# A change to a kernel

A Trainium2 kernel in raw Bass. Each change is traced through the code before it is run; then its result is given, and at the end why.

## The inputs

From the reference program:

~~~python
kernel_name = 'mk_gnn_resnorm_d4_gnn_r8_0bc39b'
~~~

The reference program's inputs, by name, type and shape:

~~~text
x: float32 [12500, 128]
src: int32 [200000]
dst: int32 [200000]
edge_type_4: int32 [200000]
edge_weight: float32 [200000]
edge_weight1: float32 [200000, 1]
L0_gnn_W: float32 [128, 128]
L0_gnn_b: float32 [128]
L1_gnn_W_res: float32 [128, 128]
L1_gnn_W_msg: float32 [257, 128]
L1_gnn_b_msg: float32 [128]
L1_gnn_W_upd: float32 [256, 128]
L1_gnn_b_upd: float32 [128]
L2_gnn_Wq: float32 [128, 128]
L2_gnn_bq: float32 [128]
L2_gnn_Wk: float32 [128, 128]
L2_gnn_bk: float32 [128]
L2_gnn_Wv: float32 [128, 128]
L2_gnn_bv: float32 [128]
L2_gnn_Wr: float32 [128, 128]
L2_gnn_br: float32 [128]
L3_gnn_weight: float32 [5, 128, 128]
L3_gnn_bias: float32 [5, 128]
~~~

## The kernel

This version passes the check below. Parts that the changes do not touch are left out, as marked.

~~~python
from contextlib import ExitStack
import concourse.bass as bass
import numpy as np
from concourse import mybir
F32, BF16, I32, U32 = mybir.dt.float32, mybir.dt.bfloat16, mybir.dt.int32, mybir.dt.uint32
ALU, ACT, AX = mybir.AluOpType, mybir.ActivationFunctionType, mybir.AxisListType
P = 128
D = 128
N, E = 12500, 200000
QUAD = 4
QE = QUAD * P
TILES = 16
QUADS = TILES // QUAD
GE = TILES * P
GROUPS = -(-E // GE)
EP = GROUPS * GE
NT = EP // P
NB = -(-N // P)
NP = NB * P
STEP = 7
STEPS = NB // STEP
# ... lines 22 to 28 stand in the diff
def made(n):
    return n + 1
def free(n):
    return n - 1
def landed(k, dmas):
    return 16 * dmas * (k + 1)
def landed_before(k, dmas):
    return 16 * dmas * k
def any_yet(count):
    return not isinstance(count, int) or count > 0
# ... lines 39 to 71 left out
        for stage, lead in stages:
# ... lines 73 to 88 left out
        for stage, lag in stages:
# ... lines 90 to 103 left out
def pool_wait(pool, sem, value):
    pool.wait_ge(sem, value)
    pool.nop(nofuse=True)
class Memory:
# ... lines 108 to 110 left out
    def sb(self, name, shape, dt=F32):
        return self.ctx.enter_context(self.nc.sbuf_tensor(f"{self.phase}_{name}", shape, dt))
    def ps(self, name, shape):
        return self.ctx.enter_context(self.nc.psum_tensor(f"{self.phase}_{name}_psum", shape, F32))
    def sem(self, name):
        self.sems.append(self.nc.alloc_semaphore(name=f"{self.phase}_{name}"))
        return self.sems[-1]
# ... lines 118 to 123 left out
def edge_row(v, after, row, edge, part, part2):
# ... lines 125 to 128 left out
    after(v.tensor_tensor(row, part, part2, ALU.bitwise_or))
def by_step(flat, n):
    return flat.rearrange("(b p) f -> p b f", p=P)[:, bass.ds(n * STEP, STEP), :]
def row_to_all(row, n):
    return row[0:1, bass.ds(n * GE, GE)].broadcast_to([P, GE])
def prologue(nc, a, t, keep):
    with ExitStack() as ctx:
        m = Memory(nc, ctx, "pro")
        cur, prev, src = m.sb("cur", [GROUPS, GE], I32), m.sb("prev", [GROUPS, GE], I32), m.sb("src", [GROUPS, GE], I32)
        place, inside = m.sb("place", [GROUPS, GE]), m.sb("inside", [GROUPS, GE])
        same, far, seed = m.sb("same", [GROUPS, GE], BF16), m.sb("far", [GROUPS, GE], BF16), m.sb("seed", [GROUPS, GE], BF16)
# ... lines 140 to 146 stand in the diff
        tile_ix = m.sb("tileix", [P, FB], U32)
        stage = m.sb("stage", [P, 2, FSTEP], U32)
        rows = m.sb("rows", [P, 2, FSTEP, P], I32)
        junk2 = m.sb("junk2", [P, P])
        rs_next = m.sb("rsnext", [P, NB])
# ... lines 152 to 159 stand in the diff
        block = ctx.enter_context(nc.Block())
        ROWS_READY = 3
# ... lines 162 to 170 stand in the diff
            sp.dma_start(inside[:, :], a["inside"]).then_inc(edges_in, 16)
            sp.dma_start(src[:, :], a["src_flat"].rearrange("(g e) -> g e", e=GE)).then_inc(more_in, 16)
            sp.dma_start(typ[:, :], a["typ_pt"]).then_inc(more_in, 16)
            sp.dma_start(keep.src_ix[:, :], a["src_pt"].bitcast(U32)).then_inc(more_in, 16)
            sp.wait_ge(rows_ready, ROWS_READY)
            sp.dma_start(t["same"].rearrange("o (g e) -> (o g) e", e=GE), same[:, :]).then_inc(stored, 16)
            sp.dma_start(t["far"].rearrange("o (g e) -> (o g) e", e=GE), far[:, :]).then_inc(stored, 16)
            sp.dma_start(t["seed"].rearrange("o (g e) -> (o g) e", e=GE), seed[:, :]).then_inc(stored, 16)
            sp.dma_start(t["digits"].rearrange("d (g e) -> g d e", e=GE), digits[:, :, :]).then_inc(stored, 16)
            sp.wait_ge(counted, 1)
            with nc.allow_non_contiguous_dma("a node's number per partition"):
                sp.dma_start(t["rs"][0:FB * P].rearrange("(b p) -> p b", p=P), rs[:, :]).then_inc(rs_out, 16)
                sp.wait_ge(rs_out, 16)
                sp.dma_start(rs_next[:, :], t["rs"][1:1 + NP].rearrange("(b p) -> p b", p=P)).then_inc(rs_in, 16)
            sp.wait_ge(stored, 16 * 4)
# ... lines 186 to 199 stand in the diff
                pool_wait(pool, staged, made(n))
                for c in range(FSTEP):
                    pool.indirect_dma_start(out=rows[:, h, c, :], out_offset=None, in_=a["dst_tiles"][:, :], in_offset=bass.IndirectOffsetOnAxis(ap=stage[:, h, c:c + 1], axis=0)).then_inc(rows_in[h], 16)
            skewed(pool, FB // FSTEP, gather, lambda n, h, k: None)
        @block.vector
        def _(v):
            steps = 0
            def after(ins):
                nonlocal steps
                ins.then_inc(dve, 1)
# ... lines 210 to 215 stand in the diff
            after(v.tensor_scalar(starts[:, :], same[:, :], -1.0, 1.0, ALU.mult, ALU.add))
            after(v.tensor_tensor(starts[:, :], starts[:, :], place[:, :], ALU.mult))
            v.tensor_tensor_scan(seed[:, :], inside[:, :], starts[:, :], 0.0, ALU.mult, ALU.max).then_inc(rows_ready, 1)
            v.wait_ge(more_in, 16 * 3)
            after(v.tensor_scalar(digit[:, :], src[:, :], 7, None, ALU.logical_shift_right))
            after(v.tensor_copy(digits[:, 0, :], digit[:, :]))
# ... lines 222 to 236 stand in the diff
                for c in range(FSTEP):
                    counted_one = v.tensor_scalar(junk2[:, :], rows[:, h, c, :], nid[:, bass.ds(n * FSTEP + c, 1)], 0.0, ALU.is_lt, ALU.add, accum_out=within[:, bass.ds(n * FSTEP + c, 1)])
                    counted_one.then_inc(within_made, 1)
                    v.wait_ge(within_made, FSTEP * n + c + 1)
            skewed(v, FB // FSTEP, to_stage, count)
            v.scalar_tensor_tensor(rs[:, :], tile_of[:, :], float(P), within[:, :], ALU.mult, ALU.add).then_inc(counted, 1)
            v.wait_ge(rs_in, 16)
            v.wait_ge(counted, 1)
            after(v.tensor_tensor(keep.has[:, :], rs_next[:, :], rs[:, 0:NB], ALU.is_gt))
            after(v.tensor_scalar(edge[:, :], rs_next[:, :], -1.0, 0.0, ALU.add, ALU.max))
# ... lines 247 to 253 left out
def seed_tiles(nc, t, keep, phase):
    with ExitStack() as ctx:
        m = Memory(nc, ctx, phase)
        rows = m.sb("rows", [GROUPS, TILES, D])
        gathered, stored = m.sem("gathered"), m.sem("stored")
        block = ctx.enter_context(nc.Block())
        firsts = t["seeds"][0:EP, :].rearrange("(g p t) f -> g p t f", p=P, t=TILES)[:, 0, :, :]
        @block.gpsimd
        def _(pool):
            for c in range(TILES):
                pool.indirect_dma_start(out=rows[:, c, :], out_offset=None, in_=t["nodes"][:, :], in_offset=bass.IndirectOffsetOnAxis(ap=keep.first_ix[:, c:c + 1], axis=0)).then_inc(gathered, 16)
        @block.sync
        def _(sp):
            sp.wait_ge(gathered, 16 * TILES)
            sp.dma_start(firsts, rows[:, :, :]).then_inc(stored, 16)
            sp.wait_ge(stored, 16)
def node_phase(nc, a, t, keep, layer, out):
    ins = [["x"], ["x", "acc0", "acc1", "acc2", "acc3"], ["own", "upd"], ["own"], ["own"]][layer]
    cat = [D, 4 * D, 4 * D, 5 * D, 0][layer]
    own = [None, 2 * D, 3 * D, 4 * D, None][layer]
# ... lines 274 to 281 left out
    if layer in (2, 3, 4):
        ins = [f"own{layer - 1}" if x == "own" else x for x in ins]
    outs = [(f"own{layer}" if x == "own" else x, c, w) for x, c, w in outs]
    with ExitStack() as ctx:
        m = Memory(nc, ctx, f"node{layer}")
        xin = [m.sb(f"in_{x}", [P, 2, STEP, D]) for x in ins]
        xh = m.sb("xh", [P, 2, STEP, D])
        last_ix, seed_ix = m.sb("last_ix", [P, 2, STEP], U32), m.sb("seed_ix", [P, 2, STEP], U32)
        if got:
            res = m.sb("res", [P, 2, STEP, got])
            resT = m.sb("resT", [P, STEP * P])
        if norm:
            stats, mv = m.sb("stats", [P, STEP, 6]), m.sb("mv", [P, STEP, 2])
            dev, inv = m.sb("dev", [P, STEP]), m.sb("inv", [P, STEP])
# ... lines 296 to 301 stand in the diff
            w, bias = m.sb("w", [P, cat]), m.sb("bias", [P, cat])
            xT = m.sb("xT", [P, 2, STEP * P])
# ... lines 304 to 310 stand in the diff
        seeds_landed = [m.sem("seeds_landed0"), m.sem("seeds_landed1")]
        last_ix_made, seed_ix_made = m.sem("last_ix_made"), m.sem("seed_ix_made")
        xh_made, tr_made, xT_made = (m.sem(x) for x in ("xh_made", "tr_made", "xT_made"))
        mm_made, mm_used, dev_made, mv_made, dve = (m.sem(x) for x in ("mm_made", "mm_used", "dev_made", "mv_made", "dve"))
        pre_made, preT_made, upd_made, res_masked = (m.sem(x) for x in ("pre_made", "preT_made", "upd_made", "res_masked"))
        block = ctx.enter_context(nc.Block())
        n_out = len(outs) if outs else 1
        n_weights = (2 if cat else 0) + (layer == 2)
        @block.sync
        def _(sp):
            if cat:
                sp.dma_start(w[:, :], a[f"w{layer}"]).then_inc(weights_in, 16)
                sp.dma_start(bias[:, :], a[f"b{layer}"].rearrange("(o c) -> o c", o=1).broadcast_to([P, cat])).then_inc(weights_in, 16)
            if layer == 2:
                sp.dma_start(wupd[:, :], a["w_upd"]).then_inc(weights_in, 16)
            def load(n, h, k):
                if any_yet(free(n)):
                    sp.wait_ge(xh_made, free(n))
                for x, to in zip(ins, xin):
                    sp.dma_start(to[:, h, :, :], by_step(t[x], n)).then_inc(in_landed[h], 16)
            def store(n, h, k):
                if cat:
                    sp.wait_ge(mm_used, STEP * (n + 1))
                    for x, c, wd in outs:
                        sp.dma_start(by_step(t[x], n), res_out[:, h, :, c:c + wd]).then_inc(out_landed[h], 16)
# ... lines 336 to 342 left out
        def _(pool):
            table = {2: "sum1", 3: "sum2", 4: "max3"}.get(layer)
            def gather(n, h, k):
                pool_wait(pool, last_ix_made, made(n))
                if any_yet(free(n)):
                    pool_wait(pool, pre_made if layer == 2 else xh_made, free(n))
                for b in range(STEP):
                    pool.indirect_dma_start(out=res[:, h, b, :], out_offset=None, in_=t[table][:, :], in_offset=bass.IndirectOffsetOnAxis(ap=last_ix[:, h, b:b + 1], axis=0)).then_inc(res_landed[h], 16)
            def scatter(n, h, k):
                pool_wait(pool, seed_ix_made, made(n))
                pool_wait(pool, mm_used, STEP * (n + 1))
                for b in range(STEP):
                    pool.indirect_dma_start(out=t["seeds"][:, :], out_offset=bass.IndirectOffsetOnAxis(ap=seed_ix[:, h, b:b + 1], axis=0), in_=res_out[:, h, b, seeded:seeded + D], in_offset=None).then_inc(seeds_landed[h], 16)
            if got or seeded is not None:
                stepped(pool, ([(gather, 3)] if got else []) + ([(scatter, 0)] if seeded is not None else []))
            if seeded is not None:
                for h in range(2):
                    pool_wait(pool, seeds_landed[h], landed(STEPS // 2 - 1, STEP))
        @block.tensor
# ... lines 362 to 367 stand in the diff
                    pe.wait_ge(xT_made, free(n))
                for b in range(STEP):
                    mm = pe.transpose(tr_ps[:, b * P:(b + 1) * P], res[:, h, b, :], keep.ident[:, :])
                mm.then_inc(pre_made, 1)
                pe.wait_ge(preT_made, made(n))
                if any_yet(free(n)):
                    pe.wait_ge(xh_made, free(n))
                for b in range(STEP):
                    mm = pe.matmul(upd_ps[h][:, b * P:(b + 1) * P], resT[:, b * P:(b + 1) * P], wupd[:, :], start=True, stop=True)
                mm.then_inc(upd_made, 1)
            def turn(n, h, k):
                pe.wait_ge(xh_made, made(n))
                if any_yet(made(n - 1)):
                    pe.wait_ge(xT_made, made(n - 1))
                for b in range(STEP):
                    mm = pe.transpose(tr_ps[:, b * P:(b + 1) * P], xh[:, h, b, :], keep.ident[:, :])
                mm.then_inc(tr_made, 1)
            def multiply(n, h, k):
                pe.wait_ge(xT_made, made(n))
                for b in range(STEP):
                    if any_yet(STEP * n + b - 1):
# ... lines 389 to 400 stand in the diff
        @block.scalar
        def _(act):
            def last_indices(n, h, k):
                if any_yet(landed_before(k, STEP)):
                    act.wait_ge(res_landed[h], landed_before(k, STEP))
                act.copy(last_ix[:, h, :], keep.last_ix[:, bass.ds(n * STEP, STEP)]).then_inc(last_ix_made, 1)
            def seed_indices(n, h, k):
                if any_yet(landed_before(k, STEP)):
                    act.wait_ge(seeds_landed[h], landed_before(k, STEP))
                act.copy(seed_ix[:, h, :], keep.seed_ix[:, bass.ds(n * STEP, STEP)]).then_inc(seed_ix_made, 1)
# ... lines 411 to 414 left out
                act.copy(resT[:, :], tr_ps[:, 0:STEP * P]).then_inc(preT_made, 1)
            def root_and_copy(n, h, k):
                if norm:
                    act.wait_ge(mv_made, made(n))
                    act.activation(dev[:, :], mv[:, :, 1], ACT.Sqrt, bias=keep.eps[:, :]).then_inc(dev_made, 1)
                if cat:
                    act.wait_ge(tr_made, made(n))
# ... lines 422 to 433 stand in the diff
                nonlocal done
                ins.then_inc(dve, 1)
                done += 1
                v.wait_ge(dve, chain * n + done)
            def mask(n, h, k):
                v.wait_ge(res_landed[h], landed(k, STEP))
                return v.tensor_tensor(res[:, h, :, :], res[:, h, :, :], has_of(n).broadcast_to([P, STEP, D]), ALU.mult)
# ... lines 441 to 444 left out
            def normalise(n, h, k):
# ... lines 446 to 487 left out
                else:
                    if any_yet(landed_before(k, n_out)):
                        v.wait_ge(out_landed[h], landed_before(k, n_out))
# ... lines 491 to 494 left out
            def add_bias(n, h, k):
                if any_yet(landed_before(k, n_out)):
                    v.wait_ge(out_landed[h], landed_before(k, n_out))
                if seeded is not None:
                    if any_yet(landed_before(k, STEP)):
                        v.wait_ge(seeds_landed[h], landed_before(k, STEP))
                for b in range(STEP):
                    v.wait_ge(mm_made, STEP * n + b + 1)
                    v.tensor_tensor(res_out[:, h, b, :], mm_ps[(h * STEP + b) % 2][:, 0:cat], bias[:, :], ALU.add).then_inc(mm_used, 1)
# ... lines 504 to 507 left out
def edges_sum0(nc, a, t, keep):
    with ExitStack() as ctx:
        m = Memory(nc, ctx, "edge0")
        seeds, seed = m.sb("seeds", [P, 2, TILES, D]), m.sb("seed", [P, 2, GE], BF16)
# ... lines 512 to 520 left out
        consts_in, place_value_made = m.sem("consts_in"), m.sem("place_value_made")
        edges_in = [m.sem(f"edges_in{h}") for h in range(2)]
        spread_made, src_made, equal_made, masked_made, dup_made, row_made, weighted_made, sum_made, sums_made, ix_made, ix_step = (
            m.sem(x) for x in ("spread_made", "src_made", "equal_made", "masked_made", "dup_made", "row_made", "weighted_made", "sum_made",
                               "sums_made", "ix_made", "ix_step"))
        added = [m.sem(f"added{k}") for k in range(ACCS)]
        block = ctx.enter_context(nc.Block())
# ... lines 528 to 531 left out
        def _(sp):
            for to, of in ((lower, a["lower"]), (trash, a["trash"]), (place_value_in, a["place_value"])):
                sp.dma_start(to[:, :], of).then_inc(consts_in, 16)
            def load(n, h, k):
                if any_yet(QUADS * free(n)):
                    sp.wait_ge(weighted_made, QUADS * free(n))
                sp.dma_start(seed[:, h, :], row_to_all(t["seed"], n)).then_inc(edges_in[h], 16)
                sp.dma_start(digits[:, h, :], t["digits"][:, bass.ds(n * GE, GE)]).then_inc(edges_in[h], 16)
                sp.dma_start(w[:, h, :], a["w_pt"][:, bass.ds(n * TILES, TILES)]).then_inc(edges_in[h], 16)
            def load_seeds(n, h, k, j):
                if any_yet(QUADS * (n - 2) + j + 1):
                    sp.wait_ge(row_made, QUADS * (n - 2) + j + 1)
                sp.dma_start(seeds[:, h, j * QUAD:(j + 1) * QUAD, :].rearrange("p t f -> p (t f)"), by_group(t["seeds"][0:EP, :], n)[:, j * QUAD * D:(j + 1) * QUAD * D]).then_inc(edges_in[h], 16)
            pipelined(sp, [(load_seeds, 0), (at_group(load), 0)])
        @block.gpsimd
        def _(pool):
            def add(n, h, k, j):
                if j == 0:
                    pool_wait(pool, ix_made, made(n))
                pool_wait(pool, sums_made, QUADS * n + j + 1)
                for c in range(QUAD):
                    e = j * QUAD + c
                    if any_yet(16 * (PER_ACC * n + e // ACCS)):
                        pool_wait(pool, added[e % ACCS], 16 * (PER_ACC * n + e // ACCS))
                    pool.indirect_dma_start(out=t[f"acc{e % ACCS}"][:, :], out_offset=bass.IndirectOffsetOnAxis(ap=ix[:, h, e:e + 1], axis=0), in_=sums[:, h, e, :], in_offset=None, compute_op=ALU.add).then_inc(added[e % ACCS], 16)
            pipelined(pool, [(add, 0)])
            for k in range(ACCS):
                pool_wait(pool, added[k], 16 * PER_ACC * GROUPS)
        @block.tensor
        def _(pe):
            pe.wait_ge(place_value_made, 1)
            def spread_quad(n, h, k, j):
# ... lines 564 to 572 left out
                for c in range(QUAD):
                    e = j * QUAD + c
                    mm = pe.matmul(row_ps[j % 2][:, c * D:(c + 1) * D], spread[:, h, e * P:(e + 1) * P], seeds[:, h, e, :], start=True, stop=True)
                mm.then_inc(row_made, 1)
            def sum_quad(n, h, k, j):
# ... lines 578 to 582 left out
                for c in range(QUAD):
                    mm = pe.matmul(sum_ps[j % 2][:, c * D:(c + 1) * D], equal[:, j % 2, c, :], weighted[:, j % 2, c, :], start=True, stop=True)
# ... lines 585 to 587 left out
        def _(act):
# ... lines 589 to 607 left out
        def _(v):
# ... lines 609 to 616 left out
            def compare(n, h, k, j):
# ... lines 618 to 622 left out
                own = srcf[:, h, j * QUAD:(j + 1) * QUAD].unsqueeze(2).broadcast_to([P, QUAD, P])
# ... lines 624 to 649 left out
        self.rows = m.sb("rows", [P, 2, TILES, width])
        self.out = m.sb("out", [P, 2, TILES, out_width])
        self.ix_made = m.sem("ix_made")
        self.edges_in, self.stored = ([m.sem(f"{x}{h}") for h in range(2)] for x in ("edges_in", "stored"))
        self.rows_in = [[m.sem(f"rows_in{h}_{j}") for j in range(QUADS)] for h in range(2)]
# ... lines 655 to 672 left out
def edges_sum1(nc, a, t, keep):
    with ExitStack() as ctx:
        m = Memory(nc, ctx, "edge1")
        g = Gathered(m, D, D, 4)
        seeds, seed, same = m.sb("seeds", [P, 2, TILES, D]), m.sb("seed", [P, 2, GE], BF16), m.sb("same", [P, 2, GE], BF16)
# ... lines 678 to 681 left out
        consts_in = m.sem("consts_in")
        spread_made, pre_made, msg_made, run_made, turned, out_made, zeroed = (m.sem(x) for x in ("spread_made", "pre_made", "msg_made", "run_made", "turned", "out_made", "zeroed"))
        block = ctx.enter_context(nc.Block())
        @block.sync
        def _(sp):
            sp.dma_start(w_dist[:, :], a["w_dist"]).then_inc(consts_in, 16)
            def load(n, h, k):
                if any_yet(QUADS * free(n)):
                    sp.wait_ge(run_made, QUADS * free(n))
                sp.dma_start(seed[:, h, :], row_to_all(t["seed"], n)).then_inc(g.edges_in[h], 16)
                sp.dma_start(seeds[:, h, :, :].rearrange("p t f -> p (t f)"), by_group(t["seeds"][0:EP, :], n)).then_inc(g.edges_in[h], 16)
                sp.dma_start(same[:, h, :], row_to_all(t["same"], n)).then_inc(g.edges_in[h], 16)
                sp.dma_start(dist[:, h, :], a["ed_row"][:, bass.ds(n * GE, GE)]).then_inc(g.edges_in[h], 16)
            def store(n, h, k):
                sp.wait_ge(out_made, QUADS * made(n))
                sp.dma_start(by_group(t["sum1"], n), g.out[:, h, :, :].rearrange("p t f -> p (t f)")).then_inc(g.stored[h], 16)
            two_ahead(sp, GROUPS, load, store)
            for h in range(2):
                sp.wait_ge(g.stored[h], landed(GROUPS // 2 - 1, 1))
        @block.gpsimd
        def _(pool):
            g.gather(pool, t["a1"], pre_made)
        @block.tensor
        def _(pe):
            pe.wait_ge(consts_in, 16)
            def sum_quad(n, h, k, j):
# ... lines 708 to 711 left out
                ps = msg_ps[j % 2]
# ... lines 713 to 719 left out
                for c in range(QUAD):
                    mm = pe.matmul(ps[:, c * P:(c + 1) * P], g.rows[:, h, j * QUAD + c, :], keep.ident[:, :], start=False, stop=c == QUAD - 1)
                mm.then_inc(pre_made, 1)
            def turn_quad(n, h, k, j):
# ... lines 724 to 727 left out
                for c in range(QUAD):
                    mm = pe.transpose(turn_ps[j % 2][:, c * P:(c + 1) * P], run[:, j % 2, c * P:(c + 1) * P], keep.ident[:, :])
# ... lines 730 to 732 left out
        def _(act):
            def relu(n, h, k, j):
                q = QUADS * n + j
                act.wait_ge(pre_made, made(q))
                if any_yet(free(q)):
                    act.wait_ge(run_made, free(q))
                act.activation(msg[:, j % 2, :], msg_ps[j % 2][:, :], ACT.Relu).then_inc(msg_made, 1)
                g.next_indices(act, keep.src_ix, n, h, k, j)
            def copy_out(n, h, k, j):
                if j == 0 and any_yet(landed_before(k, 1)):
                    act.wait_ge(g.stored[h], landed_before(k, 1))
                act.wait_ge(turned, made(QUADS * n + j))
                act.copy(g.out[:, h, j * QUAD:(j + 1) * QUAD, :], turn_ps[j % 2][:, :].rearrange("p (c f) -> p c f", f=D)).then_inc(out_made, 1)
            g.first_indices(act, keep.src_ix)
            pipelined(act, [(relu, 0), (copy_out, 1)])
        @block.vector
        def _(v):
            v.memset(run[:, 1, QE - 1:QE], 0.0).then_inc(zeroed, 1)
            v.wait_ge(zeroed, 1)
            def spread_group(n, h, k):
                v.wait_ge(g.edges_in[h], landed(k, g.edge_dmas))
                if any_yet(QUADS * free(n)):
                    v.wait_ge(pre_made, QUADS * free(n))
                v.tensor_scalar(spread[:, h, :], seed[:, h, :], keep.iota[:, 0:1], None, ALU.is_equal).then_inc(spread_made, 1)
            def scan(n, h, k, j):
                q = QUADS * n + j
                v.wait_ge(msg_made, made(q))
                if any_yet(free(q)):
                    v.wait_ge(turned, free(q))
                if any_yet(q):
                    v.wait_ge(run_made, q)
                v.tensor_tensor_scan(run[:, j % 2, :], same[:, h, j * QE:(j + 1) * QE], msg[:, j % 2, :], run[:, (j - 1) % 2, QE - 1:QE], ALU.mult, ALU.add).then_inc(run_made, 1)
            pipelined(v, [(at_group(spread_group), -1), (scan, 0)])
def edges_max3(nc, a, t, keep):
    with ExitStack() as ctx:
# ... lines 768 to 771 left out
        turned_in, run_made, turned, out_made, zeroed = (m.sem(x) for x in ("turned_in", "run_made", "turned", "out_made", "zeroed"))
        block = ctx.enter_context(nc.Block())
        @block.sync
        def _(sp):
            def load(n, h, k):
                if any_yet(QUADS * free(n)):
                    sp.wait_ge(run_made, QUADS * free(n))
                sp.nop(nofuse=True)
                sp.dma_start(far[:, h, :], row_to_all(t["far"], n)).then_inc(g.edges_in[h], 16)
            def store(n, h, k):
                sp.wait_ge(out_made, QUADS * made(n))
                sp.dma_start(by_group(t["max3"], n), g.out[:, h, :, :].rearrange("p t f -> p (t f)")).then_inc(g.stored[h], 16)
            two_ahead(sp, GROUPS, load, store)
            for h in range(2):
                sp.wait_ge(g.stored[h], landed(GROUPS // 2 - 1, 1))
        @block.gpsimd
        def _(pool):
            g.gather(pool, t["rel"], turned_in)
        @block.tensor
        def _(pe):
            def turn_in(n, h, k, j):
# ... lines 793 to 796 left out
                for c in range(QUAD):
                    mm = pe.transpose(in_ps[j % 2][:, c * P:(c + 1) * P], g.rows[:, h, j * QUAD + c, :], keep.ident[:, :])
                mm.then_inc(turned_in, 1)
            def turn_out(n, h, k, j):
# ... lines 801 to 804 left out
                for c in range(QUAD):
                    mm = pe.transpose(turn_ps[j % 2][:, c * P:(c + 1) * P], run[:, j % 2, c * P:(c + 1) * P], keep.ident[:, :])
# ... lines 807 to 809 left out
        def _(act):
            def copy_out(n, h, k, j):
                if j == 0 and any_yet(landed_before(k, 1)):
                    act.wait_ge(g.stored[h], landed_before(k, 1))
                act.wait_ge(turned, made(QUADS * n + j))
                act.copy(g.out[:, h, j * QUAD:(j + 1) * QUAD, :], turn_ps[j % 2][:, :].rearrange("p (c f) -> p c f", f=D)).then_inc(out_made, 1)
                g.next_indices(act, keep.rel_ix, n, h, k, j)
            g.first_indices(act, keep.rel_ix)
            pipelined(act, [(copy_out, 0)])
        @block.vector
        def _(v):
            v.memset(run[:, 1, QE - 1:QE], 0.0).then_inc(zeroed, 1)
            v.wait_ge(zeroed, 1)
            def scan(n, h, k, j):
                q = QUADS * n + j
                if j == 0:
                    v.wait_ge(g.edges_in[h], landed(k, 1))
                v.wait_ge(turned_in, made(q))
                if any_yet(free(q)):
                    v.wait_ge(turned, free(q))
                if any_yet(q):
                    v.wait_ge(run_made, q)
                v.tensor_tensor_scan(run[:, j % 2, :], far[:, h, j * QE:(j + 1) * QE], in_ps[j % 2][:, :], run[:, (j - 1) % 2, QE - 1:QE], ALU.add, ALU.max).then_inc(run_made, 1)
            pipelined(v, [(scan, 0)])
def edges_attend2(nc, a, t, keep):
    with ExitStack() as ctx:
        m = Memory(nc, ctx, "edge2")
        g = Gathered(m, 2 * D, TW, 3)
        seeds, seed, far = m.sb("seeds", [P, 2, TILES, D]), m.sb("seed", [P, 2, GE], BF16), m.sb("far", [P, 2, GE], BF16)
# ... lines 839 to 845 left out
        consts_in, zeroed = m.sem("consts_in"), m.sem("zeroed")
# ... lines 847 to 851 left out
        block = ctx.enter_context(nc.Block())
        @block.sync
        def _(sp):
            sp.dma_start(heads[:, :], a["heads"]).then_inc(consts_in, 16)
            sp.dma_start(negident[:, :], a["negident"]).then_inc(consts_in, 16)
            def load(n, h, k):
                if any_yet(QUADS * free(n)):
                    sp.wait_ge(fall_made, QUADS * free(n))
                sp.dma_start(seed[:, h, :], row_to_all(t["seed"], n)).then_inc(g.edges_in[h], 16)
                sp.dma_start(seeds[:, h, :, :].rearrange("p t f -> p (t f)"), by_group(t["seeds"][0:EP, :], n)).then_inc(g.edges_in[h], 16)
                sp.dma_start(far[:, h, :], row_to_all(t["far"], n)).then_inc(g.edges_in[h], 16)
            def store(n, h, k):
                sp.wait_ge(num_out, QUADS * made(n))
                sp.wait_ge(den_out, QUADS * made(n))
                sp.dma_start(by_group(t["sum2"], n), g.out[:, h, :, :].rearrange("p t f -> p (t f)")).then_inc(g.stored[h], 16)
            two_ahead(sp, GROUPS, load, store)
            for h in range(2):
                sp.wait_ge(g.stored[h], landed(GROUPS // 2 - 1, 1))
        @block.gpsimd
        def _(pool):
            g.gather(pool, t["kv"], v_turned)
        @block.tensor
        def _(pe):
            pe.wait_ge(consts_in, 16 * 2)
            def queries_keys(n, h, k, j):
# ... lines 877 to 882 left out
                for c in range(QUAD):
                    e = j * QUAD + c
                    mm = pe.matmul(q_ps[:, c * P:(c + 1) * P], seeds[:, h, e, :], spread[:, h, e * P:(e + 1) * P], start=True, stop=True)
# ... lines 886 to 889 left out
                for c in range(QUAD):
                    mm = pe.transpose(k_ps[:, c * P:(c + 1) * P], g.rows[:, h, j * QUAD + c, 0:D], keep.ident[:, :])
# ... lines 892 to 898 left out
            def values(n, h, k, j):
# ... lines 900 to 902 left out
                for c in range(QUAD):
                    mm = pe.transpose(v_ps[:, c * P:(c + 1) * P], g.rows[:, h, j * QUAD + c, D:2 * D], keep.ident[:, :])
# ... lines 905 to 909 left out
            def turn_out(n, h, k, j):
# ... lines 911 to 914 left out
                for c in range(QUAD):
                    mm = pe.transpose(num_ps[:, c * P:(c + 1) * P], num[:, j % 2, c * P:(c + 1) * P], keep.ident[:, :])
# ... lines 917 to 920 left out
                for c in range(QUAD):
                    mm = pe.transpose(den_ps[:, c * P:(c + 1) * P], den[:, j % 2, c * P:(c + 1) * P], keep.ident[:, :])
# ... lines 923 to 925 left out
        def _(act):
# ... lines 927 to 967 left out
        def _(v):
            v.memset(top[:, 1, QE:QE + 1], 0.0).then_inc(zeroed, 1)
            v.memset(num[:, 1, QE - 1:QE], 0.0).then_inc(zeroed, 1)
            v.memset(den[:, 1, QE - 1:QE], 0.0).then_inc(zeroed, 1)
            v.wait_ge(zeroed, 3)
            v.memset(one[:, :], 1.0).then_inc(one_made, 1)
            def products(n, h, k, j):
# ... lines 975 to 979 left out
                v.tensor_tensor(prod[:, j % 2, :], k_ps[:, :], q_sb[:, j % 2, :], ALU.mult).then_inc(prod_made, 1)
            def maxima(n, h, k, j):
# ... lines 982 to 988 left out
                v.tensor_tensor_scan(top[:, j % 2, 1:QE + 1], far[:, h, j * QE:(j + 1) * QE], s_ps[j % 2][:, :], top[:, (j - 1) % 2, QE:QE + 1], ALU.add, ALU.max).then_inc(top_made, 1)
            def falls(n, h, k, j):
# ... lines 991 to 995 left out
                v.tensor_tensor(fall[:, j % 2, :], top[:, j % 2, 0:QE], top[:, j % 2, 1:QE + 1], ALU.subtract).then_inc(diff_made, 1)
            def forget(n, h, k, j):
                q = QUADS * n + j
                v.wait_ge(diff_made, made(q))
                v.tensor_tensor(fall[:, j % 2, :], fall[:, j % 2, :], far[:, h, j * QE:(j + 1) * QE], ALU.add).then_inc(fall_made, 1)
            def weigh(n, h, k, j):
# ... lines 1002 to 1006 left out
                v.tensor_tensor(val[:, j % 2, :], v_ps[:, :], ex[:, j % 2, :], ALU.mult).then_inc(val_made, 1)
            def sums(n, h, k, j):
# ... lines 1009 to 1014 left out
                v.tensor_tensor_scan(den[:, j % 2, :], fade[:, j % 2, :], ex[:, j % 2, :], den[:, (j - 1) % 2, QE - 1:QE], ALU.mult, ALU.add).then_inc(den_made, 1)
                v.wait_ge(val_made, made(q))
                v.tensor_tensor_scan(num[:, j % 2, :], fade[:, j % 2, :], val[:, j % 2, :], num[:, (j - 1) % 2, QE - 1:QE], ALU.mult, ALU.add).then_inc(num_made, 1)
# ... lines 1018 to 1040 left out
        keep, m = Keep(), Memory(nc, ctx, "keep")
        keep.ident, keep.iota, keep.eps = m.sb("ident", [P, P]), m.sb("iota", [P, 1]), m.sb("eps", [P, 1])
        keep.has, keep.last_ix, keep.seed_ix = m.sb("has", [P, NB]), m.sb("lastix", [P, NB], U32), m.sb("seedix", [P, NB], U32)
        keep.first_ix = m.sb("firstix", [GROUPS, TILES], U32)
        keep.src_ix, keep.rel_ix = m.sb("srcix", [P, NT], U32), m.sb("relix", [P, NT], U32)
# ... lines 1046 to 1053 left out
        seed_tiles(nc, t, keep, "tiles2")
        edges_attend2(nc, a, t, keep)
        node_phase(nc, a, t, keep, 3, out)
        edges_max3(nc, a, t, keep)
        node_phase(nc, a, t, keep, 4, out)
def constants():
    p, e = np.arange(P), np.arange(GE) % P
    node = lambda blocks: (np.arange(blocks)[None, :] * P + p[:, None]).astype(np.float32)
# ... lines 1062 to 1067 stand in the diff
        "inside": np.broadcast_to(e > 0, (GROUPS, GE)).astype(np.float32),
        "nid": node(FB),
        "spare": node(NB) + EP,
        "lower": np.tri(P, P, -1, dtype=np.float32),
        "trash": (NP + p[:, None]).astype(np.float32),
        "place_value": np.repeat([[float(P)], [1.0]], P, 1).astype(np.float32),
        "heads": (np.kron(np.eye(HEADS), np.ones((HC, HC))) / np.sqrt(HC)).astype(np.float32),
    }
def laid_out(i):
    def filled(x, rows, value):
        x = np.asarray(x)
        return np.concatenate([x, np.full((rows - len(x), *x.shape[1:]), value, x.dtype)])
    def by_partition(x):
        return np.ascontiguousarray(x.reshape(NT, P).T)
    g = {k: np.asarray(v) for k, v in i.items()}
    src, dst = filled(g["src"], EP, N), filled(g["dst"], EP, NP - 1)
    zero = np.zeros(D, np.float32)
    msg, upd = g["L1_gnn_W_msg"], g["L1_gnn_W_upd"]
    rel_w, rel_b = g["L3_gnn_weight"], g["L3_gnn_bias"]
    return {
        "x": filled(g["x"], NP, 0),
# ... lines 1089 to 1094 stand in the diff
        "w0": np.ascontiguousarray(g["L0_gnn_W"].T), "b0": g["L0_gnn_b"],
        "w1": np.concatenate([msg[:D], msg[D:2 * D], g["L1_gnn_W_res"], upd[:D]], 1),
        "b1": np.concatenate([zero, g["L1_gnn_b_msg"], zero, g["L1_gnn_b_upd"]]),
        "w_dist": msg[2 * D:], "w_upd": upd[D:],
        "w2": np.concatenate([g[f"L2_gnn_W{x}"] for x in "kvqr"], 1),
        "b2": np.concatenate([g[f"L2_gnn_b{x}"] for x in "kvqr"]),
        "w3": np.concatenate(list(rel_w), 1), "b3": rel_b.reshape(-1),
    }
# ... lines 1103 to 1112 left out
~~~

## The check

Each version is built for the chip and then run in the instruction-level simulator with its race detector on. The run must end, and the outputs must be finite and agree with the reference within bounds. A version can fail by a data race, a semaphore race, a deadlock, NaN or inf, wrong values, a read of memory that it has not written, or a refusal by the build. The simulator fills memory that was never written with NaN and refuses most reads of bytes that still belong to an earlier tile.

## Change 1, to the kernel above

~~~diff
--- before.py
+++ after.py
@@ -22,7 +22,9 @@
 FB, FSTEP = 100, 10
 HEADS, HC = 4, 32
 RELS = 4
+CHUNKS = -(-NT // P)
 ACCS = 4
+ACC_ROWS = (NP + P) // P
 TW = D + HEADS
 FAR = 3.0e38
 EPS = 1e-5
@@ -140,7 +142,12 @@
         starts, digit = m.sb("starts", [GROUPS, GE]), m.sb("digit", [GROUPS, GE], I32)
         digits = m.sb("digits", [GROUPS, 2, GE], BF16)
         typ = m.sb("typ", [P, NT], I32)
-        firsti, first, junk = m.sb("firsti", [P, NT], I32), m.sb("first", [P, NT]), m.sb("junk", [P, NT])
+        first, low, high = (m.sb(x, [P, CHUNKS], I32) for x in ("first", "low", "high"))
+        lowf, highf = m.sb("lowf", [P, CHUNKS]), m.sb("highf", [P, CHUNKS])
+        low_hot, high_hot = m.sb("low_hot", [P, CHUNKS, P]), m.sb("high_hot", [P, CHUNKS, FB])
+        place_row, upper, ones = m.sb("place_row", [P, P]), m.sb("upper", [P, P]), m.sb("ones", [P, P])
+        hist, smaller = m.sb("hist", [P, FB]), m.sb("smaller", [P, FB])
+        hist_ps, within_ps, total_ps = m.ps("hist", [P, FB]), m.ps("smaller", [P, FB]), m.ps("total", [P, FB])
         nid = m.sb("nid", [P, FB])
         spare = m.sb("spare", [P, NB])
         before, tile_of, within, rs = (m.sb(x, [P, FB]) for x in ("before", "tileof", "within", "rs"))
@@ -152,8 +159,9 @@
         edge, part, part2 = (m.sb(x, [P, NB], I32) for x in ("edge", "part", "part2"))
         zero = m.sb("zero", [P, TILES * D])
         consts_in, edges_in, more_in = m.sem("consts_in"), m.sem("edges_in"), m.sem("more_in")
-        dve, zeroed, stored, rs_out, rs_in = m.sem("dve"), m.sem("zeroed"), m.sem("stored"), m.sem("rs_out"), m.sem("rs_in")
+        dve, zeroed, stored, rs_out, rs_in = m.sem("dve"), [m.sem("zeroed0"), m.sem("zeroed1")], m.sem("stored"), m.sem("rs_out"), m.sem("rs_in")
         within_made = m.sem("within_made")
+        hot_made, hist_made, hist_copied, smaller_made = m.sem("hot_made"), m.sem("hist_made"), m.sem("hist_copied"), m.sem("smaller_made")
         zero_made, staged, counted = m.sem("zero_made"), m.sem("staged"), m.sem("counted")
         rows_in = [m.sem("rows_in0"), m.sem("rows_in1")]
         rows_ready = m.sem("rows_ready")
@@ -162,9 +170,8 @@
         seeds = t["seeds"]
         @block.sync
         def _(sp):
-            for to, of in ((nid, a["nid"]), (spare, a["spare"]), (keep.ident, a["ident"]), (keep.iota, a["iota"]), (keep.eps, a["eps"]), (keep.first_ix, a["dst_first"].rearrange("(g t) -> g t", t=TILES).bitcast(U32))):
+            for to, of in ((nid, a["nid"]), (spare, a["spare"]), (keep.ident, a["ident"]), (keep.iota, a["iota"]), (keep.eps, a["eps"]), (first, a["first_pt"]), (place_row, a["place_row"]), (upper, a["upper"]), (keep.first_ix, a["dst_first"].rearrange("(g t) -> g t", t=TILES).bitcast(U32))):
                 sp.dma_start(to[:, :], of).then_inc(consts_in, 16)
-            sp.dma_start(firsti[:, :], a["dst_first"].rearrange("(o t) -> o t", o=1).broadcast_to([P, NT])).then_inc(consts_in, 16)
             sp.dma_start(cur[:, :], a["dst_prev"][1:1 + EP].rearrange("(g e) -> g e", e=GE)).then_inc(edges_in, 16)
             sp.dma_start(prev[:, :], a["dst_prev"][0:EP].rearrange("(g e) -> g e", e=GE)).then_inc(edges_in, 16)
             sp.dma_start(place[:, :], a["place"]).then_inc(edges_in, 16)
@@ -186,14 +193,26 @@
         @block.scalar
         def _(act):
             act.wait_ge(zero_made, 1)
-            with act.Fori(0, GROUPS) as g:
-                nc.scalar.dma_start(seeds[bass.ds(g * GE, GE), :].rearrange("(p t) f -> p (t f)", p=P), zero[:, :]).then_inc(zeroed, 16)
-            for k in range(ACCS):
-                rows_k = (NP + P) // P
-                for lo in range(0, rows_k, TILES):
-                    w = min(TILES, rows_k - lo)
-                    act.dma_start(t[f"acc{k}"].rearrange("(p t) f -> p (t f)", p=P)[:, lo * D:(lo + w) * D], zero[:, 0:w * D]).then_inc(zeroed, 16)
-            act.wait_ge(zeroed, 16 * (GROUPS + ACCS * -(-((NP + P) // P) // TILES)))
+            def clear(g, h, k):
+                if any_yet(k):
+                    act.wait_ge(zeroed[h], 16 * k)
+                act.dma_start(seeds[bass.ds(g * GE, GE), :].rearrange("(p t) f -> p (t f)", p=P), zero[:, :]).then_inc(zeroed[h], 16)
+            for g in range(2):
+                clear(g, g, 0)
+            with act.Fori(1, GROUPS // 2) as i:
+                for h in range(2):
+                    clear(2 * i + h, h, i)
+            for h in range(2):
+                act.wait_ge(zeroed[h], 16 * (GROUPS // 2))
+        @block.tensor
+        def _(pe):
+            pe.wait_ge(hot_made, 1)
+            for c in range(CHUNKS):
+                mm = pe.matmul(hist_ps[:, :], low_hot[:, c, :], high_hot[:, c, :], start=c == 0, stop=c == CHUNKS - 1)
+            mm.then_inc(hist_made, 1)
+            pe.wait_ge(hist_copied, 1)
+            pe.matmul(within_ps[:, :], upper[:, :], hist[:, :], start=True, stop=True)
+            pe.matmul(total_ps[:, :], ones[:, :], hist[:, :], start=True, stop=True).then_inc(smaller_made, 1)
         @block.gpsimd
         def _(pool):
             def gather(n, h, k):
@@ -210,6 +229,26 @@
                 steps += 1
                 v.wait_ge(dve, steps)
             v.memset(zero[:, :], 0.0).then_inc(zero_made, 1)
+            after(v.memset(ones[:, :], 1.0))
+            v.wait_ge(consts_in, 16 * 9)
+            after(v.tensor_scalar(low[:, :], first[:, :], P - 1, None, ALU.bitwise_and))
+            after(v.tensor_scalar(high[:, :], first[:, :], 7, None, ALU.logical_shift_right))
+            after(v.tensor_copy(lowf[:, :], low[:, :]))
+            after(v.tensor_copy(highf[:, :], high[:, :]))
+            for c in range(CHUNKS):
+                v.tensor_scalar(low_hot[:, c, :], place_row[:, :], lowf[:, c:c + 1], None, ALU.is_equal)
+                hot = v.tensor_scalar(high_hot[:, c, :], place_row[:, 0:FB], highf[:, c:c + 1], None, ALU.is_equal)
+            hot.then_inc(hot_made, 1)
+            v.wait_ge(hist_made, 1)
+            v.tensor_copy(hist[:, :], hist_ps[:, :]).then_inc(hist_copied, 1)
+            v.wait_ge(smaller_made, 1)
+            after(v.tensor_tensor_scan(smaller[:, :], ones[:, 0:FB], total_ps[:, :], 0.0, ALU.mult, ALU.add))
+            after(v.tensor_tensor(smaller[:, :], smaller[:, :], total_ps[:, :], ALU.subtract))
+            after(v.tensor_tensor(before[:, :], smaller[:, :], within_ps[:, :], ALU.add))
+            after(v.tensor_scalar(tile_of[:, :], before[:, :], -1.0, 0.0, ALU.add, ALU.max))
+            after(v.tensor_copy(tile_ix[:, :], tile_of[:, :]))
+            for h in range(2):
+                v.tensor_copy(stage[:, h, :], tile_ix[:, h * FSTEP:(h + 1) * FSTEP]).then_inc(staged, 1)
             v.wait_ge(edges_in, 16 * 4)
             after(v.tensor_tensor(same[:, :], cur[:, :], prev[:, :], ALU.is_equal))
             v.tensor_scalar(far[:, :], same[:, :], -1.0, FAR, ALU.add, ALU.mult).then_inc(rows_ready, 1)
@@ -222,15 +261,10 @@
             after(v.tensor_scalar(digit[:, :], src[:, :], P - 1, None, ALU.bitwise_and))
             v.tensor_copy(digits[:, 1, :], digit[:, :]).then_inc(rows_ready, 1)
             v.scalar_tensor_tensor(keep.rel_ix[:, :], typ[:, :], float(NP), keep.src_ix[:, :], ALU.mult, ALU.add)
-            v.wait_ge(consts_in, 16 * 7)
-            after(v.tensor_copy(first[:, :], firsti[:, :]))
-            for b in range(FB):
-                after(v.tensor_scalar(junk[:, :], first[:, :], nid[:, b:b + 1], 0.0, ALU.is_lt, ALU.add, accum_out=before[:, b:b + 1]))
-            after(v.tensor_scalar(tile_of[:, :], before[:, :], -1.0, 0.0, ALU.add, ALU.max))
-            after(v.tensor_copy(tile_ix[:, :], tile_of[:, :]))
             def to_stage(n, h, k):
-                if any_yet(landed_before(k, FSTEP)):
-                    v.wait_ge(rows_in[h], landed_before(k, FSTEP))
+                if isinstance(n, int) and n < 2:
+                    return
+                v.wait_ge(rows_in[h], landed_before(k, FSTEP))
                 v.tensor_copy(stage[:, h, :], tile_ix[:, bass.ds(n * FSTEP, FSTEP)]).then_inc(staged, 1)
             def count(n, h, k):
                 v.wait_ge(rows_in[h], landed(k, FSTEP))
@@ -296,6 +330,8 @@
         if layer == 2:
             wupd = m.sb("wupd", [P, D])
             upd_ps = [m.ps(f"upd{i}", [P, 1024]) for i in range(2)]
+        if layer == 0:
+            zero, zero_made, zeroed = m.sb("zero", [P, TILES * D]), m.sem("zero_made"), m.sem("zeroed")
         if layer == 3:
             den = m.sb("den", [P, STEP, HEADS])
         if cat:
@@ -304,7 +340,7 @@
             res_out = m.sb("out", [P, 2, STEP, cat])
             mm_ps = [m.ps(f"mm{i}", [P, 1024 if cat > 512 else 512]) for i in range(2)]
         tr_ps = m.ps("tr", [P, 1024])
-        weights_in = m.sem("weights_in")
+        weights_in, own_added = m.sem("weights_in"), m.sem("own_added")
         in_landed = [m.sem("in_landed0"), m.sem("in_landed1")]
         res_landed = [m.sem("res_landed0"), m.sem("res_landed1")]
         out_landed = [m.sem("out_landed0"), m.sem("out_landed1")]
@@ -362,6 +398,8 @@
         def _(pe):
             if n_weights:
                 pe.wait_ge(weights_in, 16 * n_weights)
+            if own is not None:
+                pe.wait_ge(own_added, 1)
             def update(n, h, k):
                 pe.wait_ge(res_masked, made(n))
                 if any_yet(free(n)):
@@ -389,12 +427,8 @@
                         pe.wait_ge(mm_used, STEP * n + b - 1)
                     slot = mm_ps[(h * STEP + b) % 2]
                     rows = xT[:, h, b * P:(b + 1) * P]
-                    mm = pe.matmul(slot[:, 0:min(cat, 512)], rows, w[:, 0:min(cat, 512)], start=True, stop=own is None or own >= 512)
-                    if own is not None and own < 512:
-                        mm = pe.matmul(slot[:, own:own + D], rows, keep.ident[:, :], start=False, stop=True)
-                    if cat > 512:
-                        pe.matmul(slot[:, 512:cat], rows, w[:, 512:cat], start=True, stop=False)
-                        mm = pe.matmul(slot[:, own:own + D], rows, keep.ident[:, :], start=False, stop=True)
+                    for c in range(0, cat, 512):
+                        mm = pe.matmul(slot[:, c:min(cat, c + 512)], rows, w[:, c:min(cat, c + 512)], start=True, stop=True)
                     mm.then_inc(mm_made, 1)
             if cat:
                 stepped(pe, [(multiply, 0)] + ([(update, 2)] if layer == 2 else []) + [(turn, 1)])
@@ -422,12 +456,24 @@
                     if any_yet(STEP * free(n)):
                         act.wait_ge(mm_made, STEP * free(n))
                     act.copy(xT[:, h, :], tr_ps[:, 0:STEP * P]).then_inc(xT_made, 1)
+            if layer == 0:
+                act.wait_ge(zero_made, 1)
+                for k in range(ACCS):
+                    for lo in range(0, ACC_ROWS, TILES):
+                        wd = min(TILES, ACC_ROWS - lo)
+                        act.dma_start(t[f"acc{k}"].rearrange("(p t) f -> p (t f)", p=P)[:, lo * D:(lo + wd) * D], zero[:, 0:wd * D]).then_inc(zeroed, 16)
             stepped(act, ([(last_indices, 3)] if got else []) + ([(copy_sums, 2)] if layer == 2 else []) + [(root_and_copy, 1)]
                     + ([(seed_indices, 0)] if seeded is not None else []))
+            if layer == 0:
+                act.wait_ge(zeroed, 16 * ACCS * -(-ACC_ROWS // TILES))
         @block.vector
         def _(v):
+            if layer == 0:
+                v.memset(zero[:, :], 0.0).then_inc(zero_made, 1)
             if cat:
                 v.wait_ge(weights_in, 16 * n_weights)
+            if own is not None:
+                v.tensor_tensor(w[:, own:own + D], w[:, own:own + D], keep.ident[:, :], ALU.add).then_inc(own_added, 1)
             chain = {0: 0, 1: 6, 2: 4, 3: 7, 4: 4}[layer]
             done = 0
             def after(ins, n):
@@ -1062,6 +1108,7 @@
     return {
         "ident": np.eye(P, dtype=np.float32),
         "negident": -np.eye(P, dtype=np.float32),
+        "place_row": np.broadcast_to(p, (P, P)).astype(np.float32), "upper": np.tri(P, P, -1, dtype=np.float32).T,
         "iota": p[:, None].astype(np.float32),
         "eps": np.full((P, 1), EPS, np.float32),
         "place": np.broadcast_to(e, (GROUPS, GE)).astype(np.float32),
@@ -1089,6 +1136,7 @@
         "src_flat": src, "src_pt": by_partition(src),
         "dst_prev": np.concatenate([np.array([-1], dst.dtype), dst]),
         "dst_tiles": dst.reshape(NT, P), "dst_first": np.ascontiguousarray(dst[::P]),
+        "first_pt": filled(dst[::P], CHUNKS * P, FB * P).reshape(CHUNKS, P).T,
         "typ_pt": by_partition(filled(g["edge_type_4"], EP, 0)),
         "w_pt": by_partition(filled(g["edge_weight"], EP, 0)),
         "ed_row": filled(g["edge_weight1"], EP, 0).reshape(1, EP),
~~~

### Trace

1. Hunks in order.
 - Constants `CHUNKS` = ceil(1568/128) = 13 and `ACC_ROWS` = 12672/128 = 99.
 - Prologue buffers: `firsti`, `first` and `junk` of [P, 1568] become [P, 13] tensors, one-hots, `place_row`, `upper`, `ones`, `hist`, `smaller` and three [P, 100] PSUM tensors.
 - Semaphores: `zeroed` becomes a pair; `hot_made`, `hist_made`, `hist_copied`, `smaller_made` are new.
 - SP: the constant loads change.
 - Scalar: the seeds are cleared in two parities and the acc clearing leaves. A tensor block is new.
 - Vector: `before` comes from a histogram, the first two stages are written early, and `to_stage` skips them.
 - Node phase: layer 0 zeroes the accs; `own_added`; identity added into `w`; one matmul loop over 512-column pieces.
 - Host arrays `place_row`, `upper`, `first_pt`.

2. Constant loads. The list is nid, spare, ident, iota, eps, first, place_row, upper, first_ix: nine DMAs, 144. The vector wait is `16 * 9`, the full count, so no partial sum can meet it. The removed `16 * 7` wait also guarded `nid` for `count`; the new wait stands earlier on the same queue. SP issues all of these before any wait of its own, so the earlier wait cannot block them.

3. Host values. `dst[::P]` has 1568 entries, padded to 1664 with 12800, reshaped (13, 128) and transposed to [128, 13]. That matches `first`. A pad gives high = 100, which equals none of 0..99, so it adds nothing. `place_row` is 0..127 in every row. `upper` is the transpose of tri(-1): upper[k, m] = 1 where k < m. Both `upper` and `first_pt` are transposed views with no `ascontiguousarray`. How the harness copies them is not printed; their shape and values are right.

4. Does the histogram equal the old count? `matmul(hist_ps, low_hot[:, c, :], high_hot[:, c, :])` has K = 128, M = 128, N = 100: hist[l, b] counts firsts equal to 128b + l, accumulated over c = 0, 1..11, 12 with start at 0 and stop at 12. `within_ps`[m, b] sums hist[k, b] over k < m. `total_ps` holds the column total on all partitions. The scan gives the inclusive prefix over b, the subtract makes it exclusive, and the add gives the firsts below 128b + m. The old `is_lt` against nid counted the same. The counts are at most 1568, exact in fp32.

5. Operand rules. The AND and the shift run on int32 with the form already used for `digit`. `lowf[:, c:c + 1]` is a [P, 1] fp32 scalar. `tensor_tensor(smaller, smaller, total_ps)` and the add with `within_ps` have one PSUM input each, and the scan has one too; the limit in the Trainium skill's page "PSUM — Partial Sum Buffer" is one tensor input from PSUM. Every output on the vector side is in SBUF.

6. Could the three small PSUM tensors share a bank, 400 bytes each? Suppose they do. The start of `within_ps` clears bits, but the hist group is closed, and its data was read before `pe.wait_ge(hist_copied, 1)` passed. The start of `total_ps` clears the bits of `within_ps`, not its data, and nothing accumulates afterwards. Vector reads begin after `smaller_made`, when no matmul is left. Placement does not matter.

7. One-hot ordering. Twenty-six vector writes carry one increment, on the last `hot`. Does `hot_made` cover the earlier 25? Their inputs were awaited by `after` and, for `place_row`, through `consts_in`, and their outputs are disjoint slices. The skill describes VectorE as strict FIFO, with the next op held until the pipe empties, so the final completion follows the others. `ones` was awaited through `dve`, and `upper` through `consts_in` on the vector queue before `hot_made`; PE inherits both. `hist` is read after `hist_copied`. In the chain smaller, smaller, before, tile_of, tile_ix, each step waits on `dve`, so no same-engine read is stale.

8. Staging. The early loop writes stage 0 from tile_ix[0:10] and stage 1 from [10:20], making staged 1 and 2. Pool `gather(0)` needs 1 and `gather(1)` needs 2. For n = 2, `to_stage` waits rows_in[0] >= 160, the ten gathers of n = 0, then makes staged 3. For n = 9, k = 4, it waits rows_in[1] >= 640 and makes staged 10. Reuse of `rows` half 0 by gather 2 needs staged 3, which must follow `count(0)` on the vector queue; that order is in `skewed`, unchanged. If trips 0 or 1 came as symbolic n, the guard would miss them and restage over a live index. The body of `skewed` is left out, so this stays open, though `any_yet` on k suggests peeled first trips. Prestaging itself touches only fresh halves.

9. Seed clearing. Trips g = 0, 1 issue with k = 0 and no wait. At i = 1 the wait is 16 on each parity; at i = 24, 384; at i = 48, 768 before g = 96 and 97. Each parity has exactly i DMAs issued before that wait, so it means all landed and no later increment can meet it. The end wait is 16 * 49 = 784, and 2 * 49 = 98 groups. Destinations are disjoint; `zero` is ready through `zero_made`.

10. Accs. Layer 0 runs four times lo = 0, 16, ..., 96: seven DMAs each, the last of width 3, total 28, and 12672 = 128 * 99 rows. The closing wait is 16 * 4 * 7 = 448. The source `zero` is memset under this phase's own `zero_made`, before the vector's weight wait. Its 8192 bytes join a phase with cat = 128, which is small. The first accumulation printed is in `edges_sum0`, and `node_phase` layer 1 reads the accs; the order of those calls is in left-out lines, but edge sums read seeds that a node phase scatters.

11. Identity in `w`. Layer 1 has columns 256..383 of 512, layer 2 384..511, layer 3 512..639 of 640. x(W + I) equals xW + x up to fp32 rounding. The vector waits `16 * n_weights`, adds in place over identical ranges, then increments `own_added`; PE waits it before any matmul. Layer 0 has own None, so neither side uses it. Nothing else reads `w`.

12. Matmul pieces. With cat = 512 there is one piece. For layer 3, c = 0 and c = 512 write 512 and 128 columns, in the first and second bank of a 1024-column slot, each start and stop. `mm` is the last, so `mm_made` still counts one per b, and the waits STEP*n+b-1 are untouched. No later start can clear an open group.

13. Space. The prologue drops 18816 bytes and adds 260 + 6656 + 5200 + 1536 + 800 = 14452, so it shrinks. Names: `pro_hist` and `pro_hist_psum` differ.

14. Weighing. No access found is unordered, no count disagrees, and the algebra matches. The riskiest new access is PE reading all the one-hot slices on one increment, closed by `hot.then_inc(hot_made, 1)` on an in-order engine; next is the early stage write, closed by `n < 2: return` if `skewed` peels. A slip in either would most likely show as a race. The forecast is a pass.

Verdict before the run: it passes the check (chance of passing: 85 in 100).

### Result

The version passed the check.

## Why change 1 passed

A near version failed with a semaphore race:

~~~text
SemaphoreRace: Activation (I-12855) waits for semaphore $104 pro_zeroed >= 16, which can be met by Activation (I-81) (incremented it to 16) and also by Activation (I-84) (incremented it to 64): on hardware the wait may pass after either.
~~~

From that version to this one (the hunks that bear on the fault; 4 others are left out):

~~~diff
--- before.py
+++ after.py
@@ -24,5 +24,4 @@
 RELS = 4
 CHUNKS = -(-NT // P)
-ZEROS_AHEAD = 3
 ACCS = 4
 ACC_ROWS = (NP + P) // P
@@ -161,5 +160,5 @@
         zero = m.sb("zero", [P, TILES * D])
         consts_in, edges_in, more_in = m.sem("consts_in"), m.sem("edges_in"), m.sem("more_in")
-        dve, zeroed, stored, rs_out, rs_in = m.sem("dve"), m.sem("zeroed"), m.sem("stored"), m.sem("rs_out"), m.sem("rs_in")
+        dve, zeroed, stored, rs_out, rs_in = m.sem("dve"), [m.sem("zeroed0"), m.sem("zeroed1")], m.sem("stored"), m.sem("rs_out"), m.sem("rs_in")
         within_made = m.sem("within_made")
         hot_made, hist_made, hist_copied, smaller_made = m.sem("hot_made"), m.sem("hist_made"), m.sem("hist_copied"), m.sem("smaller_made")
@@ -195,13 +194,15 @@
         def _(act):
             act.wait_ge(zero_made, 1)
-            def clear(g):
-                if any_yet(g - ZEROS_AHEAD):
-                    act.wait_ge(zeroed, 16 * (g - ZEROS_AHEAD))
-                act.dma_start(seeds[bass.ds(g * GE, GE), :].rearrange("(p t) f -> p (t f)", p=P), zero[:, :]).then_inc(zeroed, 16)
-            for g in range(ZEROS_AHEAD + 1):
-                clear(g)
-            with act.Fori(ZEROS_AHEAD + 1, GROUPS) as g:
-                clear(g)
-            act.wait_ge(zeroed, 16 * GROUPS)
+            def clear(g, h, k):
+                if any_yet(k):
+                    act.wait_ge(zeroed[h], 16 * k)
+                act.dma_start(seeds[bass.ds(g * GE, GE), :].rearrange("(p t) f -> p (t f)", p=P), zero[:, :]).then_inc(zeroed[h], 16)
+            for g in range(2):
+                clear(g, g, 0)
+            with act.Fori(1, GROUPS // 2) as i:
+                for h in range(2):
+                    clear(2 * i + h, h, i)
+            for h in range(2):
+                act.wait_ge(zeroed[h], 16 * (GROUPS // 2))
         @block.tensor
         def _(pe):
~~~

The easiest place to break was the clearing of `seeds` on the scalar queue. Each parity has its own `zeroed[h]`, and `act.wait_ge(zeroed[h], 16 * k)` stands when exactly k DMAs have been issued on it. The wait asks for everything outstanding, so only the last of them can meet it.

The near version kept one semaphore and `ZEROS_AHEAD = 3`. It issued g = 0 to 3 with no wait, 64 in all. At g = 4 it waited for `16 * (g - ZEROS_AHEAD)`, which is 16. The message says that wait can be met by I-81 (to 16) or I-84 (to 64), likely the DMAs of g = 0 and g = 3.

The deciding rule comes from the message: a wait must not be satisfiable by an increment that it did not count, unless that increment is ordered after the wait or after the increments that it counted. The Trainium skill's page "DMA: Bandwidth & Descriptors" agrees: DMAs in flight on one semaphore can fill each other's count, so an intermediate value does not say which landed.

In the near version, `zero` was constant, the regions disjoint, and the closing `act.wait_ge(zeroed, 16 * GROUPS)` asked for the full count. The early wait only limited how far the queue ran ahead, so by the code stale data would not follow; not run on a chip.

The trace in hindsight. The forecast was right. Step 9 decided it: 16, 384 and 768 at i = 1, 24 and 48, with exactly i DMAs issued per parity, and 16 * 49 = 784 at the end. Step 8 rested on left-out lines, the body of `skewed`, and step 10 guessed the order of calls. Step 7 leaned on the pipeline flush, which the vector page says is not a data-visibility fence; one increment covering all 26 writes therefore remains an inference for the chip. The pass settles in the simulator the peeling doubt of step 8, the call order of step 10 and the transposed host views of step 3. Step 14 ranked the one-hot reads first, while the near version broke at the clearing.

To carry over. When a DMA loop is throttled by a semaphore wait, compare the awaited count with all increments issued on that semaphore by then; if more have been issued than the wait asks for, and nothing orders the extra ones after those it counts, different DMAs can meet it.
